# Filler matmuls on the tensor engine while layer 1 attention waits for its first stacked operands and after its last row-max group

A Trainium2 kernel in raw Bass, reviewed for correctness before it was run.

## The reference

~~~python
import numpy as np
import jax
import jax.numpy as jnp
def _softmax(x, axis=-1):
    return jax.nn.softmax(x, axis=axis)
def _gelu(x):
    return jax.nn.gelu(x, approximate=True)
def _silu(x):
    return jax.nn.silu(x)
def _sigmoid(x):
    return jax.nn.sigmoid(x)
def _layernorm(x, axis=-1, eps=1e-05):
    m = jnp.mean(x, axis=axis, keepdims=True)
    v = jnp.var(x, axis=axis, keepdims=True)
    return (x - m) / jnp.sqrt(v + eps)
def _scatter_add(tgt, idx, src, axis=0):
    return tgt.at[idx].add(src)
def _segment_sum(src, seg, n):
    return jax.ops.segment_sum(src, seg, n)
kernel_name = 'mk_adaln_d2_jaxref_r8_28c836'
def setup_inputs(seed: int=0):
    np.random.seed(seed)
    _w = jnp.asarray
    def _L0_attn_setup():
        import jax, jax.numpy as jnp
        import numpy as np
        B, T, C = (2, 256, 128)
        NHEADS = 16
        HEAD_DIM = C // NHEADS
        THETA = 10000.0
        SCALE_BASE = 512.0
        GN_EPS = 1e-05
        def _rotate_half(x):
            x1 = x[..., 0::2]
            x2 = x[..., 1::2]
            return jnp.stack([-x2, x1], axis=-1).reshape(x.shape)
        def _rope_xpos(q, k, T):
            d = q.shape[-1]
            half = jnp.arange(0, d, 2, dtype=jnp.float32)
            inv_freq = 1.0 / THETA ** (half / d)
            t = jnp.arange(T, dtype=jnp.float32)
            freqs = t[:, None] * inv_freq[None, :]
            freqs = jnp.repeat(freqs, 2, axis=-1)
            scale_vec = (half + 0.4 * d) / (1.4 * d)
            power = (t - T // 2) / SCALE_BASE
            scale = scale_vec[None, :] ** power[:, None]
            scale = jnp.repeat(scale, 2, axis=-1)
            cos, sin = (jnp.cos(freqs), jnp.sin(freqs))
            q = q * (cos * scale) + _rotate_half(q) * (sin * scale)
            k = k * (cos / scale) + _rotate_half(k) * (sin / scale)
            return (q, k)
        def _decay_mask(T):
            gamma = 1.0 - 2.0 ** (-5.0 - jnp.arange(NHEADS, dtype=jnp.float32))
            idx = jnp.arange(T)
            diff = idx[:, None] - idx[None, :]
            causal = diff >= 0
            expn = jnp.where(causal, diff, 0).astype(jnp.float32)
            return jnp.where(causal[None], gamma[:, None, None] ** expn[None], 0.0)
        key = jax.random.key(seed)
        ks = jax.random.split(key, 4)
        s = 0.02
        return {'x': jax.random.normal(ks[0], (B, T, C), jnp.float32), 'w_qkv': jax.random.normal(ks[1], (3 * C, C), jnp.float32) * s, 'w_gated': jax.random.normal(ks[2], (C, C), jnp.float32) * s, 'w_proj': jax.random.normal(ks[3], (C, C), jnp.float32) * s, 'gn_weight': jnp.ones((C,), jnp.float32), 'gn_bias': jnp.zeros((C,), jnp.float32)}
    _L0_attn_in = _L0_attn_setup()
    def _L0_ffn_setup():
        import jax, jax.numpy as jnp
        import numpy as np
        D_MODEL, D_FF, N_EXPERTS, TOP_K = (128, 512, 8, 2)
        key = jax.random.key(seed)
        k0, k1, k2, k3 = jax.random.split(key, 4)
        x = jax.random.normal(k0, (2, 256, D_MODEL), dtype=jnp.float32)
        Wg = jax.random.normal(k1, (D_MODEL, N_EXPERTS), dtype=jnp.float32) * 0.02
        W1 = jax.random.normal(k2, (N_EXPERTS, D_MODEL, D_FF), dtype=jnp.float32) * 0.02
        b1 = jnp.zeros((N_EXPERTS, D_FF), dtype=jnp.float32)
        W2 = jax.random.normal(k3, (N_EXPERTS, D_FF, D_MODEL), dtype=jnp.float32) * 0.02
        b2 = jnp.zeros((N_EXPERTS, D_MODEL), dtype=jnp.float32)
        return {'x': x, 'Wg': Wg, 'W1': W1, 'b1': b1, 'W2': W2, 'b2': b2}
    _L0_ffn_in = _L0_ffn_setup()
    _L0_c = _w((lambda *s: np.random.randn(*s).astype(np.float32) * 0.05)(8, 128))
    _L0_wmod = _w((lambda *s: np.random.randn(*s).astype(np.float32) * 0.05)(128, 6 * 128) * 128 ** (-0.5))
    def _L1_attn_setup():
        import jax, jax.numpy as jnp
        import numpy as np
        D_MODEL = 128
        NUM_HEADS = 16
        HEAD_DIM = D_MODEL // NUM_HEADS
        CHUNK = 256
        BATCH = 1
        SEQ = 1024
        key = jax.random.key(seed)
        ks = jax.random.split(key, 5)
        hidden_states = jax.random.normal(ks[0], (BATCH, SEQ, D_MODEL), dtype=jnp.float32)
        scale = 0.02
        Wq = jax.random.normal(ks[1], (D_MODEL, D_MODEL), dtype=jnp.float32) * scale
        Wk = jax.random.normal(ks[2], (D_MODEL, D_MODEL), dtype=jnp.float32) * scale
        Wv = jax.random.normal(ks[3], (D_MODEL, D_MODEL), dtype=jnp.float32) * scale
        Wo = jax.random.normal(ks[4], (D_MODEL, D_MODEL), dtype=jnp.float32) * scale
        return {'hidden_states': hidden_states, 'Wq': Wq, 'Wk': Wk, 'Wv': Wv, 'Wo': Wo}
    _L1_attn_in = _L1_attn_setup()
    def _L1_ffn_setup():
        import jax, jax.numpy as jnp
        import numpy as np
        TOP_K = 2
        NUM_EXPERTS = 8
        B, T, H, F = (4, 256, 128, 512)
        key = jax.random.key(seed)
        ks = jax.random.split(key, 6)
        s_in = 1.0 / np.sqrt(H)
        s_ff = 1.0 / np.sqrt(F)
        return {'x': jax.random.normal(ks[0], (B, T, H), dtype=jnp.float32), 'router_w': jax.random.normal(ks[1], (NUM_EXPERTS, H), dtype=jnp.float32) * s_in, 'router_b': jax.random.normal(ks[2], (NUM_EXPERTS,), dtype=jnp.float32) * 0.01, 'gate_w': jax.random.normal(ks[3], (NUM_EXPERTS, F, H), dtype=jnp.float32) * s_in, 'up_w': jax.random.normal(ks[4], (NUM_EXPERTS, F, H), dtype=jnp.float32) * s_in, 'down_w': jax.random.normal(ks[5], (NUM_EXPERTS, H, F), dtype=jnp.float32) * s_ff}
    _L1_ffn_in = _L1_ffn_setup()
    _L1_c = _w((lambda *s: np.random.randn(*s).astype(np.float32) * 0.05)(8, 128))
    _L1_wmod = _w((lambda *s: np.random.randn(*s).astype(np.float32) * 0.05)(128, 6 * 128) * 128 ** (-0.5))
    _d = {'L0_attn_x': _L0_attn_in['x'], 'L0_attn_w_qkv': _L0_attn_in['w_qkv'], 'L0_attn_w_gated': _L0_attn_in['w_gated'], 'L0_attn_w_proj': _L0_attn_in['w_proj'], 'L0_attn_gn_weight': _L0_attn_in['gn_weight'], 'L0_attn_gn_bias': _L0_attn_in['gn_bias'], 'L0_ffn_Wg': _L0_ffn_in['Wg'], 'L0_ffn_W1': _L0_ffn_in['W1'], 'L0_ffn_b1': _L0_ffn_in['b1'], 'L0_ffn_W2': _L0_ffn_in['W2'], 'L0_ffn_b2': _L0_ffn_in['b2'], 'L0_c': _L0_c, 'L0_wmod': _L0_wmod, 'L1_attn_Wq': _L1_attn_in['Wq'], 'L1_attn_Wk': _L1_attn_in['Wk'], 'L1_attn_Wv': _L1_attn_in['Wv'], 'L1_attn_Wo': _L1_attn_in['Wo'], 'L1_ffn_router_w': _L1_ffn_in['router_w'], 'L1_ffn_router_b': _L1_ffn_in['router_b'], 'L1_ffn_gate_w': _L1_ffn_in['gate_w'], 'L1_ffn_up_w': _L1_ffn_in['up_w'], 'L1_ffn_down_w': _L1_ffn_in['down_w'], 'L1_c': _L1_c, 'L1_wmod': _L1_wmod}
    _x0 = _d['L0_attn_x']
    _d['L0_attn_x'] = jax.random.normal(jax.random.fold_in(jax.random.key(seed), 1), (8, 256, 128), dtype=_x0.dtype)
    del _x0
    return _d
def reference(L0_attn_x, L0_attn_w_qkv, L0_attn_w_gated, L0_attn_w_proj, L0_attn_gn_weight, L0_attn_gn_bias, L0_ffn_Wg, L0_ffn_W1, L0_ffn_b1, L0_ffn_W2, L0_ffn_b2, L0_c, L0_wmod, L1_attn_Wq, L1_attn_Wk, L1_attn_Wv, L1_attn_Wo, L1_ffn_router_w, L1_ffn_router_b, L1_ffn_gate_w, L1_ffn_up_w, L1_ffn_down_w, L1_c, L1_wmod):
    def _L0_attn_ref(x, w_qkv, w_gated, w_proj, gn_weight, gn_bias):
        import jax, jax.numpy as jnp
        import numpy as np
        B, T, C = (2, 256, 128)
        NHEADS = 16
        HEAD_DIM = C // NHEADS
        THETA = 10000.0
        SCALE_BASE = 512.0
        GN_EPS = 1e-05
        def _rotate_half(x):
            x1 = x[..., 0::2]
            x2 = x[..., 1::2]
            return jnp.stack([-x2, x1], axis=-1).reshape(x.shape)
        def _rope_xpos(q, k, T):
            d = q.shape[-1]
            half = jnp.arange(0, d, 2, dtype=jnp.float32)
            inv_freq = 1.0 / THETA ** (half / d)
            t = jnp.arange(T, dtype=jnp.float32)
            freqs = t[:, None] * inv_freq[None, :]
            freqs = jnp.repeat(freqs, 2, axis=-1)
            scale_vec = (half + 0.4 * d) / (1.4 * d)
            power = (t - T // 2) / SCALE_BASE
            scale = scale_vec[None, :] ** power[:, None]
            scale = jnp.repeat(scale, 2, axis=-1)
            cos, sin = (jnp.cos(freqs), jnp.sin(freqs))
            q = q * (cos * scale) + _rotate_half(q) * (sin * scale)
            k = k * (cos / scale) + _rotate_half(k) * (sin / scale)
            return (q, k)
        def _decay_mask(T):
            gamma = 1.0 - 2.0 ** (-5.0 - jnp.arange(NHEADS, dtype=jnp.float32))
            idx = jnp.arange(T)
            diff = idx[:, None] - idx[None, :]
            causal = diff >= 0
            expn = jnp.where(causal, diff, 0).astype(jnp.float32)
            return jnp.where(causal[None], gamma[:, None, None] ** expn[None], 0.0)
        Bx, Tx, Cx = x.shape
        qkv = x @ w_qkv.T
        q, k, v = jnp.split(qkv, 3, axis=-1)
        def to_heads(u):
            return u.reshape(Bx, Tx, NHEADS, HEAD_DIM).transpose(0, 2, 1, 3)
        q, k, v = (to_heads(q), to_heads(k), to_heads(v))
        q, k = _rope_xpos(q, k, Tx)
        mask = _decay_mask(Tx)
        scores = jnp.einsum('bhtd,bhsd->bhts', q, k) * HEAD_DIM ** (-0.5)
        scores = scores * mask[None]
        y = jnp.einsum('bhts,bhsd->bhtd', scores, v)
        y = y.transpose(0, 2, 1, 3).reshape(Bx, Tx, Cx)
        yt = y.transpose(0, 2, 1).reshape(Bx, NHEADS, HEAD_DIM, Tx)
        mean = yt.mean(axis=(2, 3), keepdims=True)
        var = yt.var(axis=(2, 3), keepdims=True)
        yn = (yt - mean) / jnp.sqrt(var + GN_EPS)
        yn = yn.reshape(Bx, Cx, Tx)
        yn = yn * gn_weight[None, :, None] + gn_bias[None, :, None]
        yn = yn.transpose(0, 2, 1)
        out = jax.nn.silu(x @ w_gated.T) * yn
        return out @ w_proj.T
    def _L0_ffn_ref(x, Wg, W1, b1, W2, b2):
        import jax, jax.numpy as jnp
        import numpy as np
        D_MODEL, D_FF, N_EXPERTS, TOP_K = (128, 512, 8, 2)
        B = x.shape[:-1]
        xs = x.reshape(-1, x.shape[-1])
        T = xs.shape[0]
        gate_logits = xs @ Wg
        weights, sel = jax.lax.top_k(gate_logits, TOP_K)
        weights = jax.nn.softmax(weights.astype(jnp.float32), axis=1).astype(x.dtype)
        h = jax.nn.relu(jnp.einsum('td,edf->etf', xs, W1) + b1[:, None, :])
        out_e = jnp.einsum('etf,efd->etd', h, W2) + b2[:, None, :]
        tok = jnp.arange(T)
        picked = out_e[sel, tok[:, None]]
        out = jnp.einsum('tk,tkd->td', weights, picked)
        return out.reshape(*B, x.shape[-1])
    def _L1_attn_ref(hidden_states, Wq, Wk, Wv, Wo):
        import jax, jax.numpy as jnp
        import numpy as np
        D_MODEL = 128
        NUM_HEADS = 16
        HEAD_DIM = D_MODEL // NUM_HEADS
        CHUNK = 256
        BATCH = 1
        SEQ = 1024
        B, S, D = hidden_states.shape
        H, hd, C = (NUM_HEADS, HEAD_DIM, CHUNK)
        Nc = S // C
        def split_heads(x):
            return x.reshape(B, S, H, hd).transpose(0, 2, 1, 3).reshape(B, H, Nc, C, hd)
        q = split_heads(hidden_states @ Wq.T)
        k = split_heads(hidden_states @ Wk.T)
        v = split_heads(hidden_states @ Wv.T)
        scores = jnp.einsum('bhnqd,bhnkd->bhnqk', q, k) / np.sqrt(hd).astype(jnp.float32)
        causal = jnp.tril(jnp.ones((C, C), dtype=bool))
        scores = jnp.where(causal, scores, -jnp.inf)
        attn = jax.nn.softmax(scores, axis=-1)
        out = jnp.einsum('bhnqk,bhnkd->bhnqd', attn, v)
        out = out.reshape(B, H, S, hd).transpose(0, 2, 1, 3).reshape(B, S, D)
        return out @ Wo.T
    def _L1_ffn_ref(x, router_w, router_b, gate_w, up_w, down_w):
        import jax, jax.numpy as jnp
        import numpy as np
        TOP_K = 2
        NUM_EXPERTS = 8
        B, T, H, F = (4, 256, 128, 512)
        logits = jnp.einsum('bth,eh->bte', x, router_w) + router_b
        topv, topi = jax.lax.top_k(logits, TOP_K)
        gates = jax.nn.softmax(topv, axis=-1)
        def body(acc, inputs):
            e, gw, uw, dw = inputs
            w = jnp.sum(gates * (topi == e), axis=-1)
            h = jax.nn.silu(jnp.einsum('bth,fh->btf', x, gw)) * jnp.einsum('bth,fh->btf', x, uw)
            y = jnp.einsum('btf,hf->bth', h, dw)
            return (acc + y * w[..., None], None)
        init = jnp.zeros_like(x)
        xs = (jnp.arange(NUM_EXPERTS), gate_w, up_w, down_w)
        out, _ = jax.lax.scan(body, init, xs)
        return out
    x = L0_attn_x
    mod = (_silu(L0_c) @ L0_wmod).reshape(L0_c.shape[0], 6, 1, -1)
    sa, ca, ga, sb, cb, gb = (mod[:, 0], mod[:, 1], mod[:, 2], mod[:, 3], mod[:, 4], mod[:, 5])
    ga = (2 * (ga >= 0) - 1) * jnp.maximum(jnp.abs(ga), 0.25)
    gb = (2 * (gb >= 0) - 1) * jnp.maximum(jnp.abs(gb), 0.25)
    h = _layernorm(x, axis=-1) * (1 + ca) + sa
    x = x + ga * _L0_attn_ref(h, L0_attn_w_qkv, L0_attn_w_gated, L0_attn_w_proj, L0_attn_gn_weight, L0_attn_gn_bias)
    h = _layernorm(x, axis=-1) * (1 + cb) + sb
    x = x + gb * _L0_ffn_ref(h, L0_ffn_Wg, L0_ffn_W1, L0_ffn_b1, L0_ffn_W2, L0_ffn_b2)
    mod = (_silu(L1_c) @ L1_wmod).reshape(L1_c.shape[0], 6, 1, -1)
    sa, ca, ga, sb, cb, gb = (mod[:, 0], mod[:, 1], mod[:, 2], mod[:, 3], mod[:, 4], mod[:, 5])
    ga = (2 * (ga >= 0) - 1) * jnp.maximum(jnp.abs(ga), 0.25)
    gb = (2 * (gb >= 0) - 1) * jnp.maximum(jnp.abs(gb), 0.25)
    h = _layernorm(x, axis=-1) * (1 + ca) + sa
    x = x + ga * _L1_attn_ref(h, L1_attn_Wq, L1_attn_Wk, L1_attn_Wv, L1_attn_Wo)
    h = _layernorm(x, axis=-1) * (1 + cb) + sb
    x = x + gb * _L1_ffn_ref(h, L1_ffn_router_w, L1_ffn_router_b, L1_ffn_gate_w, L1_ffn_up_w, L1_ffn_down_w)
    return x
_drawn_inputs = setup_inputs
def setup_inputs(seed=0):
    import zlib
    import numpy as np
    out = dict(_drawn_inputs(seed))
    spreads = {'L0_attn_gn_weight': (1.0, 0.6),
     'L0_attn_gn_bias': (0.0, 0.8),
     'L0_ffn_b1': (0.0, 0.8),
     'L0_ffn_b2': (0.0, 0.388)}
    factors = {'L0_attn_w_qkv': 6.275,
     'L0_attn_w_gated': 6.124,
     'L0_attn_w_proj': 5.859,
     'L0_ffn_W1': 4.225,
     'L0_ffn_W2': 3.42,
     'L1_attn_Wq': 8.0,
     'L1_attn_Wk': 8.0,
     'L1_attn_Wv': 8.0,
     'L1_attn_Wo': 8.0,
     'L1_ffn_router_b': 27.988}
    for name, (base, spread) in spreads.items():
        noise = np.random.default_rng([zlib.crc32(name.encode()), seed]).standard_normal(out[name].shape)
        drawn = base * np.exp(spread * noise) if base else spread * noise
        out[name] = jnp.asarray(drawn.astype(out[name].dtype))
    for name, factor in factors.items():
        out[name] = (out[name] * factor).astype(out[name].dtype)
    return out
~~~

## The kernel before

This version passed the check below.

Parts that the change does not touch are left out, as marked.

~~~python
from contextlib import ExitStack
from itertools import zip_longest
import numpy as np
import concourse.bass as bass
from concourse import mybir
F32 = mybir.dt.float32
BF16 = mybir.dt.bfloat16
I32 = mybir.dt.int32
U32 = mybir.dt.uint32
ALU = mybir.AluOpType
ACT = mybir.ActivationFunctionType
AX_X = mybir.AxisListType.X
P = 128
NB, T, C = 8, 256, 128
H, HD = 16, 8
E, F = 8, 512
TOK = NB * T
NT = TOK // P
KT = T // P
FK = F // P
CHOICES = 2
TILES = (CHOICES * TOK + E * (P - 1)) // P
RING = 4
EPS = 1e-5
FLOOR = 0.25
BIG = 3.0e38
PARTS = 3
HALF_ROWS = 64
MAX_ROW = 48
HH = H // 2
SLOTS = 12
MAX_LATE = 4
LAST_LOADS = 4
LANES = 4
STACKS = 4
TWO_ONES = float(np.array([0x3F803F80], np.uint32).view(np.float32)[0])
CONST_COLS = [("ident", P), ("causal", P), ("same_head", P),
# ... lines 38 to 43 left out
CONST_N = _o
D_MAJOR = np.arange(C).reshape(H, HD).T.reshape(-1)
def shape_constants():
# ... lines 47 to 52 left out
    d, h = p % HD, p // HD
    half = np.arange(0, HD, 2)
    inv_freq = 1.0 / 10000.0 ** (half / HD)
    t = np.arange(T)
    angle = t[None, :] * inv_freq[d // 2][:, None]
    scale = ((half + 0.4 * HD) / (1.4 * HD))[d // 2][:, None] ** ((t - T // 2) / 512.0)[None, :]
    gamma = (1.0 - 2.0 ** (-5.0 - h))[:, None]
    q_side = scale * gamma ** (t - P)[None, :] * HD ** -0.5
# ... lines 61 to 119 left out
def adaln_layers(nc, ins, out):
    ctx = ExitStack()
    with ctx:
        def sb(name, shape, dt=F32):
            return ctx.enter_context(nc.sbuf_tensor(name, [P] + shape, dt))
        def dram(name, shape, dt=F32):
            return nc.dram_tensor(name, shape, dt, kind="Internal").ap()
        handle = Named(lambda name: ctx.enter_context(nc.semaphore(name)))
# ... lines 128 to 130 left out
        X = sb("X", [NT, C])
# ... lines 132 to 139 left out
        before_b = sb("before_b", [P], BF16)
        iota_b = sb("iota_b", [P], BF16)
        ident_b = sb("ident_b", [P], BF16)
        tile_id_b = sb("tile_id_b", [CHOICES * NT], BF16)
        half_neg = sb("half_neg", [2])
# ... lines 145 to 169 left out
        V = sb("V", [2, KT, 8 * 48])
# ... lines 171 to 263 left out
        bank = [ctx.enter_context(nc.psum_tensor(f"bank{i}", [P, 512], F32)) for i in range(4)]
        pair = [ctx.enter_context(nc.psum_tensor(f"pair{i}", [P, 1024], F32)) for i in range(2)]
        P0, P1, P2, Y0 = bank
        HIDDEN = P1[:, :], P2[:, :]
        UP = Y0[:, :], pair[0][:, 0:512]
        Y_ROWS = pair[0][:, 512:512 + C], pair[1][:, 0:C]
# ... lines 270 to 286 left out
        LAG = {0: dict(scores=1, back=2, route=3, last=4, logits=4), 1: dict(max_rows=2, mods=3, back=4, logits=5, last=5)}
# ... lines 288 to 293 left out
        EXP_LEAD = SLOTS * LAG[1]["mods"]
        MAX_LEAD = SLOTS + MAX_LATE
        STEPS = {l: range(-1, NB + LAG[l]["last"]) for l in range(2)}
        @block.sync
        def _(sp):
# ... lines 299 to 312 left out
            sp.dma_start(router_w[:, 1, :], ins["router_w1"]).then_inc(sem["late_in"], 16)
            sp.dma_start(router_b[:, :], ins["router_b"].rearrange("(a e) -> a e", a=1).broadcast_to((P, E)))\
              .then_inc(sem["late_in"], 16)
            def store_h(l, b):
# ... lines 317 to 326 left out
            def load_stacks(l, b):
# ... lines 328 to 333 left out
                for a in range(2):
                    row, heads = a * HALF_ROWS, slice(a * HH * T, (a + 1) * HH * T)
                    for k_part, n in ((0, 3), (1, 2), (2, 1)):
# ... lines 337 to 339 left out
                        if n > 1:
                            k_src = k_src.unsqueeze(1).broadcast_to((HD, n, HH * T))
                        sp.dma_start(k_half[row:row + n * HD, r, :], k_src)\
                          .then_inc(sem[f"stacked{l}_{b % 2}"], 16)
                        row += n * HD
            def stack_max(b):
                sp.wait_ge(sem["max_t"], b + 1)
                at_least(sp, sem["scores_exp"], SLOTS * cnt(b - STACKS))
                for a in range(2):
                    rows = slice(a * HALF_ROWS + MAX_ROW, (a + 1) * HALF_ROWS)
                    sp.dma_start(q_half[rows, b % STACKS, :].rearrange("p (h t) -> p h t", h=HH),
                                 max_t[a * H:(a + 1) * H, b % 2, :].unsqueeze(1).broadcast_to((H, HH, T)))\
                      .then_inc(sem[f"max_in{b % 2}"], 16)
            def load_pair(l, b):
# ... lines 354 to 364 left out
            def load_mod(l, b):
# ... lines 366 to 370 left out
                sp.dma_start(mod_bc[:, b % 4, :].rearrange("p (k c) -> p k c", k=3),
                             mod_of(l, slice(2, 5), b).broadcast_to((P, 3, C))).then_inc(sem[f"mod_bc{b % 4}_{l}"], 16)
            def load_gb(l):
                if l == 1:
                    sp.wait_ge(sem["mix3_0"], NB)
                sp.dma_start(gb_bc[:, :, :], mod_of(l, 5, slice(0, NB)).broadcast_to((P, NB, C))).then_inc(sem[f"gb_bc{l}"], 16)
            sp.wait_ge(sem["mod_rows"], 1)
            sp.dma_start(mod_d, mod_rows[:, :]).then_inc(sem["mod_stored"], 16)
# ... lines 379 to 422 left out
        def _(pe):
# ... lines 424 to 430 left out
            def project_qk(l, b):
# ... lines 432 to 434 left out
                for side in range(2):
                    i = pe.matmul(P0[:, side * T:(side + 1) * T], w_qk[:, side * C:(side + 1) * C], h_t[:, b % 2],
                                  start=True, stop=True)
                i.then_inc(sem[f"qk_ps{l}"], 1)
            def project_qks(b):
# ... lines 440 to 442 left out
                for side in range(2):
                    i = pe.matmul(P1[:, side * T:(side + 1) * T], w_qks[:, side * C:(side + 1) * C], h_t[:, b % 2],
                                  start=True, stop=True)
                i.then_inc(sem["qks_ps"], 1)
            def project_v(l, b, ps):
                for k in range(KT):
                    i = pe.matmul(ps[:, k * P:(k + 1) * P], h_t[:, b % 2, k * P:(k + 1) * P], w_v[:, :],
                                  start=True, stop=True)
                if l == 0:
                    i = pe.matmul(ps[:, T:2 * T], w_gate[:, :], h_t[:, b % 2], start=True, stop=True)
                i.then_inc(sem[f"v_ps{l}"], 1)
            def retention_scores(b, g):
# ... lines 455 to 458 left out
                for n in range(2):
                    rows = slice(32 * (2 * (g % 2) + n), 32 * (2 * (g % 2) + n + 1))
                    i = pe.matmul(pair[g % 2][:, n * 512:(n + 1) * 512].rearrange("p (j t) -> p j t", j=4),
                                  qk[rows, b % 3, T + ch * P:T + (ch + 1) * P], q_heads[b % 2][rows, :, ch * P:(ch + 1) * P],
                                  start=True, stop=True)
                i.then_inc(sem["scores0"], 1)
            def retention_pv(b, g):
# ... lines 466 to 470 left out
                for j in range(4):
                    for n in range(2):
                        quad = 2 * (g % 2) + n
                        at = 32 * (4 * quad + j)
                        i = pe.matmul(Y0[32 * quad:32 * quad + 32, ch * P:(ch + 1) * P], v_wide[b % 4][:, ch, at:at + 32],
                                      probs[:, 2 * (g % 2) + n, j * P:(j + 1) * P], start=(j == 0), stop=(j == 3 and ch == 0),
                                      skip_group_check=True)
                i.then_inc(sem["pv_0"], 1)
            def keys_to_tokens(b):
# ... lines 480 to 483 left out
            def key_value_state(b):
# ... lines 485 to 489 left out
                for j in range(4):
                    i = pe.matmul(P0[:, j * 32:(j + 1) * 32].rearrange("p (q e) -> p q e", q=4), k_tok[:, :], v[j],
                                  start=True, stop=True)
                i.then_inc(sem["state_ps"], 1)
            def state_to_y(b):
                pe.wait_ge(sem["state"], b + 1)
                pe.matmul(Y0[:, P:T], state[:, :], qk[:, b % 3, P:T], start=False, stop=True, skip_group_check=True)\
                  .then_inc(sem["y_ps0_done"], 1)
            def average_heads(b):
                pe.wait_ge(sem["gn_sq"], b + 1)
                at_least(pe, sem["gated0"], cnt(b + 1))
                at_least(pe, sem["logits0"], cnt(b - 2))
                pe.matmul(P2[:, 0:2], const("head_avg"), gn_mv[:, :], start=True, stop=True).then_inc(sem["gn_avg_ps"], 1)
            def project_out(l, b):
                pe.wait_ge(sem[f"o_t{l}"], base[f"o_t{l}"] + b + 1)
                pe.wait_ge(sem[f"w_out{l}"], base[f"w_out{l}"] + b + 1)
                for k in range(KT):
                    i = pe.matmul(P1[:, k * P:(k + 1) * P], o_t[:, b % 2, k * P:(k + 1) * P], w_out[:, b % 2, :],
                                  start=True, stop=True)
                i.then_inc(sem[f"out_ps{l}"], 1)
            def transpose_h2(l, b):
# ... lines 511 to 514 left out
            def route_logits(l, b):
# ... lines 516 to 518 left out
                for k in range(KT):
                    i = pe.matmul((P2, P0)[l][:, k * E:(k + 1) * E], h2_t[:, k * P:(k + 1) * P], router_w[:, l, :],
                                  start=True, stop=True)
                i.then_inc(sem[f"logits_ps{l}"], 1)
            pe.wait_ge(sem["mod_in"], 32)
            pe.wait_ge(sem["silu_c"], 1)
            for l in range(2):
                for k in range(6):
                    i = pe.matmul(P2[:, (6 * l + k) * NB:(6 * l + k + 1) * NB], mod_w[:, l, k * C:(k + 1) * C],
                                  sc_t[:, l, :], start=True, stop=True)
            i.then_inc(sem["mod_t_ps"], 1)
            for s in STEPS[0]:
# ... lines 531 to 547 left out
                    pe.transpose(P1[:, 0:P], mod_pad[:, :], const("ident")).then_inc(sem["mod_rows_ps"], 1)
                if a is not None:
                    project_qk(0, a)
                    if s == 0:
                        pe.wait_ge(sem["mod_rows"], 1)
                    project_qks(a)
                if m is not None:
                    retention_pv(m, 0)
                    retention_scores(m, 2)
                if a is not None:
                    if a == 0:
                        pe.wait_ge(sem["mod_t"], 8)
                    at_least(pe, sem["gated0"], cnt(a - 1))
                    at_least(pe, sem["gn_avg"], cnt(s - 2))
                    at_least(pe, sem["logits0"], cnt(s - 4))
                    project_v(0, a, P2)
                if m is not None:
                    retention_pv(m, 1)
                    retention_scores(m, 3)
                    key_value_state(m)
                if z is not None:
                    at_least(pe, sem["rot_b"], cnt(s))
                    at_least(pe, sem["k_tok"], cnt(s - 1))
                    project_out(0, z)
                if m is not None:
                    retention_pv(m, 2)
                    retention_pv(m, 3)
                    state_to_y(m)
                if y is not None:
                    at_least(pe, sem["rot_a"], cnt(s))
                    at_least(pe, sem["state"], cnt(s - 1))
                    transpose_h2(0, y)
                    at_least(pe, sem["gated0"], cnt(s))
                    at_least(pe, sem["gn_avg"], cnt(s - 2))
                    at_least(pe, sem["logits0"], cnt(s - 4))
                    route_logits(0, y)
            def routing(l):
                pe.wait_ge(sem[f"picked_b{l}"], base[f"picked_b{l}"] + 1)
                pe.wait_ge(sem[f"tiles_before_b{l}"], base[f"tiles_before_b{l}"] + 1)
                if l == 0:
                    pe.wait_ge(sem["bf16_consts"], 5)
                flat = lambda t: t[:, :, :].rearrange("p e i -> p (e i)")
                pe.matmul(P0[:, 0:P], before_b[:, :], flat(picked_b), start=True, stop=False)
                pe.matmul(P0[:, 0:P], ones_b[:, :], flat(tiles_before_b), start=False, stop=True)\
                  .then_inc(sem[f"ranks_ps{l}"], 1)
                pe.wait_ge(sem[f"total_b{l}"], base[f"total_b{l}"] + 1)
                pe.matmul(P1[:, 0:E], ones_b[:, :], total_b[:, :], start=True, stop=True).then_inc(sem[f"counts_ps{l}"], 1)
                pe.wait_ge(sem[f"hot_vals{l}"], base[f"hot_vals{l}"] + 2)
                for n in range(CHOICES * NT):
                    pe.wait_ge(sem[f"hot_lane{l}"], base[f"hot_lane{l}"] + n + 1)
                    pe.matmul(P2[:, 0:2 * TILES], hot_lane[:, n % (4 * LANES), :], hot_vals[:, n].rearrange("p a j -> p (a j)"),
                              start=(n == 0), stop=(n == CHOICES * NT - 1)).then_inc(sem[f"slot_ps{l}"], 1)
            def expert_tiles(l):
                def transpose_rows(n, r, uses):
                    pe.wait_ge(sem[f"gathered{r}_{l}"], base[f"gathered{r}_{l}"] + 16 * (uses + 1))
                    pe.transpose(P0[:, 0:P], x_rows[:, r, :], const("ident")).then_inc(sem[f"x_t_e_ps{l}"], 1)
                def first(n, r):
                    pe.wait_ge(sem[f"x_t{l}"], base[f"x_t{l}"] + n + 1)
                    pe.wait_ge(sem[f"w_now{l}"], base[f"w_now{l}"] + 2 * n + 2)
                    if l == 0:
                        at_least(pe, sem["act_hid0"], n - 1)
                    at_least(pe, sem[f"hid_t{l}"], n - 1, base[f"hid_t{l}"])
                    for which, (banks, done) in enumerate(((HIDDEN, f"hidden_ps{l}"), (UP, "up_ps"))[:l + 1]):
                        for k in range(FK):
                            at = banks if l == 1 or k < FK // 2 else UP
                            i = pe.matmul(at[r % 2][:, k * P:(k + 1) * P], w_now[:, r % 2, which, k * P:(k + 1) * P],
                                          x_t[:, r % 2, :], start=True, stop=True)
                        i.then_inc(sem[done], 1)
                def second(n, r):
                    at_least(pe, sem[f"y_rows{l}"], n - 1, base[f"y_rows{l}"])
                    pe.wait_ge(sem[f"w2_now{l}"], base[f"w2_now{l}"] + (n + 1) * (2 - l))
                    if l == 0:
                        pe.wait_ge(sem["act_hid0"], n + 1)
                    pe.wait_ge(sem[f"hid_t{l}"], base[f"hid_t{l}"] + n + 1)
                    for k in range(FK):
                        i = pe.matmul(Y_ROWS[r % 2], hid_t[:, r % 2, k * P:(k + 1) * P], w2_now[:, r % 2, k, :],
                                      start=(k == 0), stop=(k == FK - 1))
                    i.then_inc(sem[f"y_ps{l}"], 1)
                def step(n, r, uses):
                    first(n, r)
                    if exists(n + 1):
                        transpose_rows(n + 1, (r + 1) % RING, uses + (r + 1) // RING)
                    if exists(n - 1):
                        second(n - 1, (r - 1) % RING)
                transpose_rows(0, 0, 0)
                all_tiles(step)
                second(TILES - 1, (TILES - 1) % RING)
            routing(0)
            expert_tiles(0)
            half = [[pair[i][:, k * 512:(k + 1) * 512] for k in range(2)] for i in range(2)]
            def max_cells(g):
                a, i = (g - 2) // 6 % 2, (g - 2) % 6
                if i < 2:
                    return a, 0, P, [4 * i + n for n in range(4)]
                return a, P, T, [2 * (i - 2) + n for n in range(2)]
            def max_scores(b, g):
                ps = half[0][g % 2]
                if g == 0:
                    pe.wait_ge(sem[f"stacked1_{b % 2}"], base[f"stacked1_{b % 2}"] + 192 * (b // 2 + 1))
                at_least(pe, sem["maxed"], SLOTS * b + g - 1)
                r = b % STACKS
                a, t0, keys, heads = max_cells(g)
                rows = slice(a * HALF_ROWS, a * HALF_ROWS + MAX_ROW)
                for n, h in enumerate(heads):
                    yield pe.matmul(ps[:, n * keys:(n + 1) * keys], q_half[rows, r, h * T + t0:h * T + t0 + P],
                                    k_half[rows, r, h * T:h * T + keys], start=(n == 0), stop=False,
                                    skip_group_check=True)
            def max_mask(b, g):
                _, _, keys, heads = max_cells(g)
                blocks = half[0][g % 2].rearrange("p (n s) -> p n s", n=len(heads))[:, :, keys - P:keys]
                pe.matmul(blocks, ident_b[:, :], neg_mask[:, :].unsqueeze(1).broadcast_to((P, len(heads), P)), start=False,
                          stop=True, skip_group_check=True).then_inc(sem["scores_max"], 1)
            def exp_scores(b, g):
                ps = half[1][g % 2]
                if g == 0:
                    pe.wait_ge(sem[f"max_in{b % 2}"], 32 * (b // 2 + 1))
                at_least(pe, sem["exped"], SLOTS * b + g - 1)
                r = b % STACKS
                for n, (h, s0, t0, cols) in enumerate(exp_cells(g)):
                    rows, at = slice(h // HH * HALF_ROWS, (h // HH + 1) * HALF_ROWS), h % HH * T
                    i = pe.matmul(ps[:, n * cols:(n + 1) * cols], k_half[rows, r, at + s0:at + s0 + P],
                                  q_half[rows, r, at + t0:at + t0 + cols], start=True, stop=True)
                    if n == 3:
                        i.then_inc(sem["scores_exp"], 1)
                    yield i
            def softmax_pv(b, g):
                bank, quad = (Y0, P2)[b % 2], g // 3
                a, j = quad // 2, quad % 2
                if is_diagonal(g):
                    pe.wait_ge(sem["probs_causal"], diagonals(b, g))
                else:
                    pe.wait_ge(sem["exped"], SLOTS * b + g + 1)
                if g == 0:
                    at_least(pe, sem["softmax_y"], b - 1)
                    pe.wait_ge(sem["v_1"], base["v_1"] + b + 1)
                for n, (h, s0, t0, cols) in enumerate(exp_cells(g)):
                    at = 48 * (4 * a + n) + 16 * j
                    out = 2 * t0 + a * P
                    i = pe.matmul(bank[32 * n:32 * n + 32, out:out + P], v_packed[b % 4][:, s0 // P, at:at + 32],
                                  probs[:, g % 4, n * P:(n + 1) * P], start=(g == 0), stop=(g == SLOTS - 1),
                                  skip_group_check=True)
                i.then_inc(sem["pv_1"], 1)
            def max_to_rows(b):
                pe.wait_ge(sem["max_parts"], 2 * (b + 1))
                for k in range(KT):
                    i = pe.transpose(P0[0:2 * H, k * 64:(k + 1) * 64].bitcast(BF16), max_parts[:, b % 2, k], ident_b[:, :])
                i.then_inc(sem["max_t_ps"], 1)
            def output_by_token(b):
                pe.wait_ge(sem["softmax_y"], b + 1)
                for k in range(4):
                    i = pe.transpose(P1[:, k * P:(k + 1) * P], y_keep[:, b % 2, k * P:(k + 1) * P], const("ident"))
                i.then_inc(sem["y_tok_ps"], 1)
            def output_by_channel(b):
                pe.wait_ge(sem["y_tok"], b + 1)
                for k in range(KT):
                    i = pe.transpose(P1[:, k * P:(k + 1) * P], y_tok[:, k, :], const("ident"))
                i.then_inc(sem["o_t_ps"], 1)
            for s in STEPS[1]:
                b = stages(1, s)
                a, mx, z, y = b["front"], b["max_rows"], b["back"], b["logits"]
                for g in range(SLOTS):
                    w, i = group_at(s, g, EXP_LEAD - 1)
                    m, j = group_at(s, g, MAX_LEAD - 1)
                    for _ in zip_longest(exp_scores(w, i) if w is not None else (), max_scores(m, j) if m is not None else ()):
                        pass
                    if m is not None:
                        max_mask(m, j)
                    w, i = group_at(s, g, EXP_LEAD + 1)
                    if w is not None:
                        softmax_pv(w, i)
                    if g == 0 and a is not None:
                        at_least(pe, sem["max_t"], cnt(s - 3))
                        transpose_x(1, a)
                    if g == 1 and y is not None:
                        at_least(pe, sem["h_t1"], cnt(s), base["h_t1"])
                        at_least(pe, sem["max_t"], cnt(s - 3))
                        transpose_h2(1, y)
                    if g == 2 and a is not None:
                        at_least(pe, sem["h2_t1"], cnt(s - 5), base["h2_t1"])
                        project_qk(1, a)
                    if g == 2 and z is not None:
                        at_least(pe, sem["v_1"], cnt(s - 1), base["v_1"])
                        output_by_token(z)
                    if g == 5 and z is not None:
                        output_by_channel(z)
                    if g == 5 and y is not None:
                        at_least(pe, sem["part1_1"], cnt(s), base["part1_1"])
                        at_least(pe, sem["rest1_1"], cnt(s), base["rest1_1"])
                        route_logits(1, y)
                    if g == 7 and mx is not None:
                        at_least(pe, sem["part1_1"], cnt(s), base["part1_1"])
                        at_least(pe, sem["rest1_1"], cnt(s), base["rest1_1"])
                        at_least(pe, sem["logits1"], cnt(s - 5), base["logits1"])
                        max_to_rows(mx)
                    if g == 7 and z is not None:
                        project_out(1, z)
                    if g == 9 and a is not None:
                        at_least(pe, sem["x_mid1"], cnt(s - 4), base["x_mid1"])
                        project_v(1, a, P1)
            routing(1)
            expert_tiles(1)
        @block.vector
        def _(ve):
            def norm_stats(l, which, b):
                tag = f"{l}_{which}"
                for k in range(KT):
                    ve.bn_stats(stats[:, which, k], X[:, b * KT + k, :]).then_inc(sem[f"stats{tag}"], 1)
                ve.wait_ge(sem[f"stats{tag}"], base[f"stats{tag}"] + 2 * (b + 1))
                for k in range(KT):
                    ve.bn_aggr(mv[:, which, k], stats[:, which, k]).then_inc(sem[f"mv{tag}"], 1)
                ve.wait_ge(sem[f"mv{tag}"], base[f"mv{tag}"] + 2 * (b + 1))
                ve.tensor_scalar(var_eps[:, which, :], mv[:, which, :, 1], EPS, None, ALU.add).then_inc(sem[f"var{tag}"], 1)
            def norm_apply(l, which, b):
                tag = f"{l}_{which}"
                ve.wait_ge(sem[f"rstd{tag}"], base[f"rstd{tag}"] + b + 1)
                if which == 0:
                    at_least(ve, sem[f"x_t_ps{l}"], cnt(b - 2), base[f"x_t_ps{l}"])
                else:
                    at_least(ve, sem[f"h_mul{l}"], cnt(b - 2), base[f"h_mul{l}"])
                for k in range(KT):
                    ve.tensor_scalar(xh[:, which, b % 2, k], X[:, b * KT + k, :], mv[:, which, k, 0:1], rstd[:, which, k:k + 1],
                                     ALU.subtract, ALU.mult).then_inc(sem[f"xh{tag}"], 1)
            def read_logits(l, b):
                ve.wait_ge(sem[f"logits_ps{l}"], base[f"logits_ps{l}"] + b + 1)
                dst = logits[:, :, b * KT:(b + 1) * KT].rearrange("p e k -> p k e")
                src = (P2, P0)[l][:, 0:KT * E].rearrange("p (k e) -> p k e", e=E)
                if l == 0:
                    ve.tensor_copy(dst, src).then_inc(sem[f"logits{l}"], 1)
                else:
                    ve.tensor_tensor(dst, src, router_b[:, :].unsqueeze(1).broadcast_to((P, KT, E)), ALU.add)\
                      .then_inc(sem[f"logits{l}"], 1)
            def add_to_x(l, b):
                ve.wait_ge(sem[f"out_ps{l}"], base[f"out_ps{l}"] + b + 1)
                xs = X[:, b * KT:(b + 1) * KT, :]
                ve.tensor_tensor(xs, P1[:, 0:T].rearrange("p (k c) -> p k c", k=KT), xs, ALU.add)\
                  .then_inc(sem[f"x_mid{l}"], 1)
            def mask_scores(b, g):
                ve.wait_ge(sem["scores0"], 4 * b + g + 1)
                at_least(ve, sem["pv_0"], 4 * b + g - 1)
                if b == 0 and g == 0:
                    ve.wait_ge(sem["consts_in"], 16)
                ve.tensor_tensor(probs[:, 2 * (g % 2):2 * (g % 2) + 2, :].rearrange("p a (n t) -> p (a n) t", t=P),
                                 pair[g % 2][:, :].rearrange("p (n t) -> p n t", t=P),
                                 const("causal").unsqueeze(1).broadcast_to((P, 8, P)), ALU.mult).then_inc(sem["masked"], 1)
            def group_stats(b):
                ve.wait_ge(sem["y_kept"], b + 1)
                ve.bn_stats(gn_stats[:, :], y_t[:, b % 3, :]).then_inc(sem["gn_stats"], 1)
                ve.wait_ge(sem["gn_stats"], 2 * b + 1)
                at_least(ve, sem["gn_avg_ps"], b)
                ve.bn_aggr(gn_mv[:, :], gn_stats[:, :]).then_inc(sem["gn_stats"], 1)
                ve.wait_ge(sem["gn_stats"], 2 * b + 2)
                ve.scalar_tensor_tensor(out=gn_mv[:, 1:2], in0=gn_mv[:, 0:1], scalar=gn_mv[:, 0:1], in1=gn_mv[:, 1:2],
                                        op0=ALU.mult, op1=ALU.add).then_inc(sem["gn_sq"], 1)
            def group_var(b):
                ve.wait_ge(sem["gn_avg"], b + 1)
                ve.scalar_tensor_tensor(out=gn_ve[:, 0:1], in0=gn_avg[:, 0:1], scalar=gn_avg[:, 0:1], in1=gn_avg[:, 1:2],
                                        op0=ALU.mult, op1=ALU.subtract).then_inc(sem["gn_neg"], 1)
                ve.wait_ge(sem["gn_neg"], b + 1)
# ... lines 806 to 891 left out
            def routing(l):
# ... lines 893 to 897 left out
                by_tile = lambda t: t.rearrange("p e i -> p i e")
                over_e = lambda t: t.unsqueeze(1).broadcast_to((P, E, NT))
                L = logits[:, :, :]
                ve.wait_ge(sem[f"logits{l}"], base[f"logits{l}"] + NB)
# ... lines 902 to 922 left out
                ve.wait_ge(sem[f"counts_ps{l}"], base[f"counts_ps{l}"] + 1)
                done(ve.tensor_tensor(over[:, :, :], P1[:, 0:E].unsqueeze(2).broadcast_to((P, E, 16)),
                                      const("steps128").unsqueeze(1).broadcast_to((P, E, 16)), ALU.is_gt))
                done(ve.tensor_reduce(n_tiles[:, :], over[:, :, :], AX_X, ALU.add))
                done(ve.tensor_tensor_scan(tile_end[:, :], ones[:, 0:E], n_tiles[:, :], 0.0, ALU.mult, ALU.add))
                done(ve.tensor_tensor(tile_start[:, :], tile_end[:, :], n_tiles[:, :], ALU.subtract))
                ve.wait_ge(sem[f"ranks_ps{l}"], base[f"ranks_ps{l}"] + 1)
                done(ve.scalar_tensor_tensor(out=place[:, :, :], in0=tile_start[:, :].unsqueeze(2).broadcast_to((P, E, NT)),
                                             scalar=float(P), in1=P0[:, 0:P].rearrange("p (e i) -> p e i", e=E),
                                             op0=ALU.mult, op1=ALU.add))
# ... lines 933 to 941 left out
                ve.wait_ge(sem[f"gap{l}"], base[f"gap{l}"] + 3)
                i = (ve.tensor_tensor(hot_tile[:, :, :], slot_tile[:, :].unsqueeze(2).broadcast_to((P, CHOICES * NT, TILES)),
                                      iota_b[:, 0:TILES].unsqueeze(1).broadcast_to((P, CHOICES * NT, TILES)),
                                      ALU.is_equal))
                i.then_inc(sem[f"gap{l}"], 1)
# ... lines 947 to 949 left out
                for n in range(0, CHOICES * NT, LANES):
                    at_least(ve, sem[f"slot_ps{l}"], n - 3 * LANES, base[f"slot_ps{l}"])
                    ve.tensor_tensor(hot_lane[:, n % (4 * LANES):n % (4 * LANES) + LANES, :],
                                     iota_b[:, :].unsqueeze(1).broadcast_to((P, LANES, P)),
                                     slot_lane[:, n:n + LANES].unsqueeze(2).broadcast_to((P, LANES, P)), ALU.is_equal)\
                      .then_inc(sem[f"hot_lane{l}"], LANES)
                done(ve.tensor_tensor(ended[:, :, :], tile_end[:, :].unsqueeze(1).broadcast_to((P, TILES, E)),
                                      const("iota")[:, 0:TILES].unsqueeze(2).broadcast_to((P, TILES, E)), ALU.is_le))
                done(ve.tensor_reduce(tile_exp_f[:, :], ended[:, :, :], AX_X, ALU.add))
                ve.tensor_scalar(tile_exp[:, :], tile_exp_f[:, :], float(E - 1), None, ALU.min).then_inc(sem[f"tile_exp{l}"], 1)
# ... lines 960 to 1028 left out
            def max_of(b, g):
                ve.wait_ge(sem["scores_max"], SLOTS * b + g + 1)
                if g == 0:
                    at_least(ve, sem["max_parts"], 2 * b)
                ps = pair[0][:, (g % 2) * 512:(g % 2 + 1) * 512]
                a, i = (g - 2) // 6 % 2, (g - 2) % 6
                if i < 2:
                    ve.tensor_reduce(row_max[:, 0, HH * a + 4 * i:HH * a + 4 * i + 4], ps.rearrange("p (h s) -> p h s", h=4),
                                     AX_X, ALU.max).then_inc(sem["maxed"], 1)
                else:
                    at = HH * a + 2 * (i - 2)
                    ve.tensor_reduce(row_max[:, 1, at:at + 2], ps.rearrange("p (h s) -> p h s", h=2), AX_X, ALU.max)\
                      .then_inc(sem["maxed"], 1)
            def split_max(b):
# ... lines 1043 to 1053 left out
            def divide(b):
# ... lines 1055 to 1059 left out
                ve.tensor_tensor(y_tok[:, :, :].rearrange("p k c -> p (k c)").rearrange("p (r x) -> p r x", x=HD), by_head[:, :, 0:HD],
                                 den_inv[:, :, :].rearrange("p k r -> p (k r)").unsqueeze(2).broadcast_to((P, 32, HD)), ALU.mult)\
                  .then_inc(sem["y_tok"], 1)
            for s in STEPS[1]:
# ... lines 1064 to 1114 left out
        def _(act):
# ... lines 1116 to 1151 left out
            for s in STEPS[0]:
# ... lines 1153 to 1187 left out
                if 0 <= s < STACKS:
                    act.copy(k_half[:, s, :].rearrange("p (h t) -> p h t", h=HH),
                             const("stack_heads").unsqueeze(2).broadcast_to((P, HH, T))).then_inc(sem["stack_heads"], 1)
                if a is not None:
                    load_expert(0, a)
# ... lines 1193 to 1246 left out
            b2 = ins["b2"].rearrange("(a e) c -> a (e c)", a=1)
            act.dma_start(B2[:, :, :].rearrange("p e c -> p (e c)"), b2.broadcast_to((P, E * C))).then_inc(sem["experts0_in"], 16)
            gap_exp_of(0)
            expert_tiles(0)
# ... lines 1251 to 1311 left out
        def _(gp):
# ... lines 1313 to 1316 left out
            def modulate_rows(l, b):
                gp.wait_ge(sem[f"xh{l}_1"], base[f"xh{l}_1"] + 2 * (b + 1))
                gp.wait_ge(sem[f"mod_bc{b % 4}_{l}"], base[f"mod_bc{b % 4}_{l}"] + 16 * (b // 4 + 1))
                wide = lambda k: mod_bc[:, b % 4, k * C:(k + 1) * C].unsqueeze(1).broadcast_to((P, KT, C))
                at_least(gp, sem[f"h_stored{l}_{b % 2}"], 16 * (b // 2), base[f"h_stored{l}_{b % 2}"])
                at_least(gp, sem[f"h2_ps{l}"], cnt(b - 2), base[f"h2_ps{l}"])
# ... lines 1323 to 1342 left out
            gp.wait_ge(sem["consts_in"], 16)
            for dst, name in ((before_b, "before"), (iota_b, "iota"), (ident_b, "ident"), (tile_id_b, "tile_id")):
                gp.tensor_copy(dst[:, :], const(name)).then_inc(sem["bf16_consts"], 1)
            gp.memset(neg_mask[:, :], 0.0).then_inc(sem["neg_mask"], 1)
# ... lines 1347 to 1372 left out
            def expert_tiles(l):
# ... lines 1374 to 1384 left out
                gp.tensor_tensor(hot_vals[:, :, 1, :], hot_tile[:, :, :],
                                 tile_id_b[:, :].unsqueeze(2).broadcast_to((P, CHOICES * NT, TILES)), ALU.mult)\
                  .then_inc(sem[f"hot_vals{l}"], 1)
                gp.wait_ge(sem[f"src_row{l}"], base[f"src_row{l}"] + 1)
# ... lines 1389 to 1397 left out
            def mix3(l, b):
# ... lines 1399 to 1401 left out
                at_least(gp, sem[f"mixed_x{l}"], b, base[f"mixed_x{l}"])
                gp.tensor_tensor(y_mix3[:, :, :], y_mix2[:, :, :], gb_bc[:, b, :].unsqueeze(1).broadcast_to((P, KT, C)),
                                 ALU.mult).then_inc(sem[f"mix3_{l}"], 1)
            expert_tiles(0)
# ... lines 1406 to 1439 left out
            for b in range(NB):
                rows = slice(b * KT, (b + 1) * KT)
                gp.wait_ge(sem["mixed1"], base["mixed1"] + 2 * (b + 1))
                gp.tensor_tensor(last_mix3[:, rows, :], last_mix2[:, rows, :],
                                 gb_bc[:, b, :].unsqueeze(1).broadcast_to((P, KT, C)), ALU.mult).then_inc(sem["mix3_1"], 1)
def kernel(**inputs):
    import concourse.bacc as bacc
# ... lines 1447 to 1476 left out
    ins = {k: nc.dram_tensor(f"in_{k}", v.shape, mybir.dt.from_np(v.dtype), kind="ExternalInput").ap()
           for k, v in arrays.items()}
    out = nc.dram_tensor("out_x", (NB, T, C), F32, kind="ExternalOutput").ap()
# ... lines 1480 to 1483 left out
~~~

## The change

The change keeps the tensor engine busy in two stretches of layer 1 attention where it would otherwise idle and fall back to its slow clock. Before the first row-max product, `first_stacks` issues a burst of constant matmuls once the third bf16 part of the first batch exists. It then issues two more for each stacking DMA that lands, until the stacks are complete. Once the row-max groups have run out, each remaining exp slot gets one constant product in place of the max scores. The results go to PSUM halves of `pair`, and no one is meant to read them.

~~~diff
--- before.py
+++ after.py
@@ -634,8 +634,18 @@
                 second(TILES - 1, (TILES - 1) % RING)
             routing(0)
             expert_tiles(0)
             half = [[pair[i][:, k * 512:(k + 1) * 512] for k in range(2)] for i in range(2)]
+            def constant_products(ps, n):
+                for _ in range(n):
+                    pe.matmul(ps[:, :].rearrange("p (n s) -> p n s", n=4), ident_b[:, :],
+                              iota_b[:, :].unsqueeze(1).broadcast_to((P, 4, P)), start=True, stop=True)
+            def first_stacks():
+                pe.wait_ge(sem["part3_1"], base["part3_1"] + 1)
+                constant_products(half[1][0], 14)
+                for n in range(1, 12):
+                    pe.wait_ge(sem["stacked1_0"], base["stacked1_0"] + 16 * n)
+                    constant_products(half[1][0], 2)
             def max_cells(g):
                 a, i = (g - 2) // 6 % 2, (g - 2) % 6
                 if i < 2:
                     return a, 0, P, [4 * i + n for n in range(4)]
@@ -707,12 +717,16 @@
                 a, mx, z, y = b["front"], b["max_rows"], b["back"], b["logits"]
                 for g in range(SLOTS):
                     w, i = group_at(s, g, EXP_LEAD - 1)
                     m, j = group_at(s, g, MAX_LEAD - 1)
+                    if (m, j) == (0, 0):
+                        first_stacks()
                     for _ in zip_longest(exp_scores(w, i) if w is not None else (), max_scores(m, j) if m is not None else ()):
                         pass
                     if m is not None:
                         max_mask(m, j)
+                    elif w is not None:
+                        constant_products(half[0][g % 2], 1)
                     w, i = group_at(s, g, EXP_LEAD + 1)
                     if w is not None:
                         softmax_pv(w, i)
                     if g == 0 and a is not None:
~~~

## The check

The check is the build for the chip, then a run in the instruction-level simulator with its race detector on. The run must end, and the outputs must be finite and agree with the reference within bounds. The ways it can end:

A. it passes
B. a data race: two accesses to the same memory (SBUF, PSUM or DRAM) that nothing orders, a PSUM bank conflict among them
C. a semaphore race: a wait that different increments can meet, or an increment or clear that is not ordered with a wait and can change what the wait sees
D. deadlock or hang: instructions wait on each other for ever, whether the build finds the cycle, the simulator stops, or the run times out
E. NaN or inf turns up in an output or on the way
F. wrong values: finite, but they differ from the reference by more than the check allows
G. a read of memory that was never written or still holds another tile's data, or an access out of bounds
H. the build refuses the kernel: no space, an operand or instruction that the hardware rules do not allow, or a check of the builder such as low-precision accumulation
I. the chip stops the program with an error

## The review, before the run

**Operands and shapes.** `ident_b` and `iota_b` are [128, 128] bf16, and the broadcast moving operand gives 4 × 128 = 512 fp32 columns, exactly one bank. `routing(0)` already made the tensor engine wait for `bf16_consts` ≥ 5, so both are written. `start=True, stop=True` leaves no group open. Safe.

**`half[1][0]` = `pair[1][:, 0:512]` at the first stack.** Its last earlier user is `Y_ROWS[1]` in `expert_tiles(0)`. TILES is 39, so tile 37 is the last one there. `second(38)` only waits for `y_rows0` ≥ 37, which leaves that read open locally. The wait on `part3_1` comes after layer 1's norm and projections. Those need the mixed X, hence every layer 0 expert row. The later `exp_scores` writes come from the same engine with `start=True`. Safe.

**Deadlock.** The (0, 0) max group falls at 12s + g = 15, that is s = 1, g = 3. `project_qk(1, 0)` was issued at s = 0, g = 2. The existing wait for 192 on `stacked1_0` already needs part 3 and all the stacking DMAs, so the new waits add no cycle.

**The waits on `stacked1_0`.** `load_stacks` issues 2 halves × 3 k-parts × (one q and one k DMA) = 12 DMAs, each adding 16 to the same semaphore. That matches the old wait, `192 * (b // 2 + 1)`. In the lines shown, the sync engine does not wait for one before issuing the next, so all twelve can be in flight together.

The old wait takes the full total, so only one set of increments can meet it. The new loop waits for `base["stacked1_0"] + 16 * n` with n = 1 to 11. The value 16 can be reached by any of the twelve, and 32 by any two. The Trainium skill, "DMA: Bandwidth & Descriptors", says that completion is not FIFO per issuing engine. It adds that an intermediate count does not tell which bytes have landed.

The filler reads no stacked bytes, so values are unaffected. As an ordering, though, each of the eleven waits is ambiguous, and a detector that checks semaphores should object. The rest of the kernel avoids this shape with `stacked{l}_{b % 2}`, `max_in{b % 2}`, `mod_bc{b % 4}_{l}` and `gathered{r}_{l}`.

**`half[0][g % 2]` after the last max group.** Max groups run with lead 15, so group k = 95 is at tick 110 (s = 9, g = 2). It is `max_scores(7, 11)` and writes `half[0][11 % 2]` = `half[0][1]`. At tick 111, g = 3, `m` is None and `w` is still live (k = 76). `constant_products(half[0][g % 2], 1)` therefore also writes `half[0][1]`.

The slot parity is the opposite of the group parity because the lead is odd. The filler thus hits the bank that `max_of(7, 11)` on the vector engine is about to reduce. The last wait on `maxed` was for 12·7 + 11 − 1 = 94, so neither group 94 nor group 95 is known to be read. `exp_scores` at tick 111 waits only on `exped` ≥ 75. `output_by_token(5)` waits on `softmax_y`, which does not visibly follow that reduction. This looks like a data race and could corrupt row maxima, but it comes 96 ticks after the first new semaphore wait.

**Later phases.** `expert_tiles(1)` reuses `pair[0]` through `UP` and `Y_ROWS`. The writer is the same engine and it starts fresh groups, so the filler adds no hazard there.

**Numerics.** Identity times iota is finite. It matters only if the late filler overwrites scores that have not been reduced.

**Least trust:** `pe.wait_ge(sem["stacked1_0"], base["stacked1_0"] + 16 * n)`, reached first. The unguarded `constant_products(half[0][g % 2], 1)` is second.

Chances: A 4%, B 33%, C 56%, D 2%, E 1%, F 2%, G 1%, H 1%, I 0%.

Forecast: C.

## The result

The version failed with a semaphore race.

~~~text
SemaphoreRace: PE (I-1983) waits for semaphore $128 stacked1_0 >= 16, which can be met by SP (I-119) (incremented it to 16) and also by SP (I-123) (incremented it to 80): on hardware the wait may pass after either.
~~~

## The repair

A later version passed the same check. Against the failing version:

~~~diff
--- before.py
+++ after.py
@@ -635,22 +635,21 @@
             routing(0)
             expert_tiles(0)
             half = [[pair[i][:, k * 512:(k + 1) * 512] for k in range(2)] for i in range(2)]
             def constant_products(ps, n):
                 for _ in range(n):
                     pe.matmul(ps[:, :].rearrange("p (n s) -> p n s", n=4), ident_b[:, :],
                               iota_b[:, :].unsqueeze(1).broadcast_to((P, 4, P)), start=True, stop=True)
             def first_stacks():
                 pe.wait_ge(sem["part3_1"], base["part3_1"] + 1)
-                constant_products(half[1][0], 14)
-                for n in range(1, 12):
-                    pe.wait_ge(sem["stacked1_0"], base["stacked1_0"] + 16 * n)
-                    constant_products(half[1][0], 2)
+                constant_products(half[1][0], 10)
+                pe.wait_ge(sem["parts_out1_0"], base["parts_out1_0"] + 16)
+                constant_products(half[1][0], 32)
             def max_cells(g):
                 a, i = (g - 2) // 6 % 2, (g - 2) % 6
                 if i < 2:
                     return a, 0, P, [4 * i + n for n in range(4)]
                 return a, P, T, [2 * (i - 2) + n for n in range(2)]
             def max_scores(b, g):
                 ps = half[0][g % 2]
                 if g == 0:
                     pe.wait_ge(sem[f"stacked1_{b % 2}"], base[f"stacked1_{b % 2}"] + 192 * (b // 2 + 1))
@@ -718,19 +717,20 @@
                 for g in range(SLOTS):
                     w, i = group_at(s, g, EXP_LEAD - 1)
                     m, j = group_at(s, g, MAX_LEAD - 1)
                     if (m, j) == (0, 0):
                         first_stacks()
                     for _ in zip_longest(exp_scores(w, i) if w is not None else (), max_scores(m, j) if m is not None else ()):
                         pass
                     if m is not None:
                         max_mask(m, j)
-                    elif w is not None:
+                    elif w is not None and s > w + 2 and w == NB - 1:
+                        pe.wait_ge(sem["maxed"], SLOTS * NB)
                         constant_products(half[0][g % 2], 1)
                     w, i = group_at(s, g, EXP_LEAD + 1)
                     if w is not None:
                         softmax_pv(w, i)
                     if g == 0 and a is not None:
                         at_least(pe, sem["max_t"], cnt(s - 3))
                         transpose_x(1, a)
                     if g == 1 and y is not None:
                         at_least(pe, sem["h_t1"], cnt(s), base["h_t1"])
~~~

## Which parts matter

Each of these was run through the same check:

- only the part of the repair at lines 644 to 647 (from `constant_products(half[1][0], 14)`) of the failing version: failed with a data race ("PsumBankConflict: PSUM bank conflict (core 0): PE WRITE(pair0) and the earlier DVE READ(pair0) both use PSUM bank 5, partitions 0-31, and nothing orders them: the earlier instruction is DVE instruction #761 and engine PE is only synchronized with DVE instructions through #759. Two engines may not access one 2048-byte PSUM bank within the same 32-partition quadrant at the same time, reads included and whether or not their bytes overlap (here partitions 0-127 on DVE and 0-127 on PE): the bank is one single-ported RAM per partition and the hardware does not")
- only the part of the repair at lines 727 to 727 (from `elif w is not None:`) of the failing version: failed with a semaphore race, as before

## Why

**The fault.** `first_stacks` contains this loop:

`for n in range(1, 12):`
`pe.wait_ge(sem["stacked1_0"], base["stacked1_0"] + 16 * n)`

It treats `stacked1_0` as a count of DMAs landing one after another. The old wait in `max_scores` asks for `192 * (b // 2 + 1)`. At 16 per DMA, that is twelve stacking DMAs per batch on one semaphore. The visible ones are issued in `load_stacks` with `.then_inc(sem[f"stacked{l}_{b % 2}"], 16)`. No visible line makes the sync engine wait for one before issuing the next.

Full total 192 can be met in only one way: all twelve have landed. A partial total can be met by different sets of DMAs. The value 16 can come from any one of those in flight, and by the same reasoning the other ten values share the defect, though the run did not reach them.

The tool stops at the smallest value. The tensor engine waits for `stacked1_0 >= 16`, which matches n = 1 with a base of 0. SP (I-119) took the semaphore to 16 in this run and SP (I-123) took it to 80, which is 5 × 16. The tool finds nothing that makes I-119's increment land before I-123's, so either may release the wait. The message does not say why it pairs I-119 with I-123 and not with another DMA.

**What removes it.** The first hunk replaces the eleven partial waits with one, `pe.wait_ge(sem["parts_out1_0"], base["parts_out1_0"] + 16)`. The run of the other hunk alone still failed with a semaphore race, so this hunk is what removes it. It is a cure for the ordering: no wait on a partial sum of `stacked1_0` remains. The unchanged wait for 192 in `max_scores` still guards the stacked bytes. The filler counts (14 + 22 before, 10 + 32 after) set only the amount of filler. The lines that increment `parts_out1_0` are left out, so its being unambiguous rests on the passing run.

**A second fault behind it.** The first hunk alone failed with a PSUM bank conflict on `pair0`, bank 5. The vector engine's read was instruction #761, and the tensor engine was synchronized only through #759. `constant_products(half[0][g % 2], 1)` is the new write to `pair0` in that stretch.

With a lead of 15, the last max group, 95, is issued at tick 110 (s = 9, g = 2) into `half[0][1]`. At tick 111, g = 3 and there is no max group, so the filler writes `half[0][1]` too. The last wait was for `maxed` ≥ 94, which covers groups 0 to 93. Group 95's reduction is therefore unordered with the filler. This count assumes `group_at` subtracts the lead from 12s + g, because its body is left out. Bank 5 agrees with it if `pair[0]` follows the four single banks.

The second hunk adds `pe.wait_ge(sem["maxed"], SLOTS * NB)`, which is 96. It orders the filler after every max reduction, and that is a real cure. The same hunk narrows the condition to `s > w + 2 and w == NB - 1`. By the same tick count, the filler then runs in ticks 120 to 130, not 111 to 130. No run separates the narrowing from the wait, so whether the wait alone would pass is not run.

Both hunks together passed and neither did alone.

## On a chip

The semaphore race would probably do no harm to values: it only shifts when the filler matmuls start, the filler reads no stacked bytes, and `max_scores` still waits for the full 192; this rests on the code. The wait itself would be unreliable on silicon, since the Trainium skill, "DMA: Bandwidth & Descriptors", says an intermediate semaphore value does not tell which bytes have landed. The bank conflict behind it would be harmful if the two accesses met in time: "PSUM — Partial Sum Buffer" in the skill says such a collision raises a hardware error and mostly gives the reader wrong data.

## The review in hindsight

The review was right. The deciding step was "The value 16 can be reached by any of the twelve, and 32 by any two", set against the old wait for the full 192. It counted the DMAs on the semaphore and asked which subsets could meet each threshold. It did not stop at noting that the filler reads no stacked data.

It also put the faults in the right order. It placed the unguarded filler in `half[0][1]` 96 ticks after the first new semaphore wait, and so chose C over B. The run with only the first hunk confirmed that second suspicion: the conflict is on `pair0`, and the bank agrees with the review's parity argument.

One detail is stated more firmly than the code shown allows: "one q and one k DMA". The q lines are left out: the visible loops give six k DMAs, and the total of 192 implies six more. That does not affect the result.

## What to carry to other kernels

When several DMAs in flight add to one semaphore, wait only for their full total; a wait on a partial sum is ambiguous even if nothing after it reads the data. Filler work added for timing needs the same checks as real work: each wait must have one possible cause, and each 32-partition quadrant of a PSUM bank written must have had its last read by another engine ordered before the write. When filler takes over a ping-pong bank, compute the bank index from the filler's own counter and from the real work's counter, because a lead can flip the parity. After one race is repaired, check the rest of the same change, since the first message can hide a second fault.
